# A change to a kernel

A Trainium2 kernel in raw Bass. Each change is traced through the code before it is run; then its result is given, and at the end why.

## The inputs

From the reference program:

~~~python
kernel_name = 'mk_sandwich_d1_jaxref_r4_f09347'
_drawn_inputs = setup_inputs
def setup_inputs(seed: int=0):
    np.random.seed(seed)
    _w = jnp.asarray
    def _L0_attn_setup():
        import jax, jax.numpy as jnp
        import numpy as np
        B, L, D, H = (4, 1024, 512, 16)
        HD = D // H
        EPS = 1e-09
        def phi(x):
            return jax.nn.elu(x) + 1.0
        key = jax.random.key(seed)
        k1, k2, k3 = jax.random.split(key, 3)
        x = jax.random.normal(k1, (B, L, D), dtype=jnp.float32)
        W_qkv = jax.random.normal(k2, (3 * D, D), dtype=jnp.float32) * D ** (-0.5)
        W_out = jax.random.normal(k3, (D, D), dtype=jnp.float32) * D ** (-0.5)
        return {'x': x, 'W_qkv': W_qkv, 'W_out': W_out}
    _L0_attn_in = _L0_attn_setup()
    def _L0_ffn_setup():
        import jax, jax.numpy as jnp
        import numpy as np
        GROUP_SIZE = 64
        def ternary_quant(w_fp32, g=GROUP_SIZE):
            w = w_fp32.astype(jnp.bfloat16)
            w_g = w.reshape(-1, g)
            scale = jnp.clip(jnp.mean(jnp.abs(w_g), axis=-1, keepdims=True), 1e-08, None)
            q = jnp.clip(jnp.round(w_g / scale), -1, 1)
            w_hat = (q * scale).reshape(w.shape)
            return w + jax.lax.stop_gradient(w_hat - w)
        def rms_norm(x):
            eps = jnp.finfo(x.dtype).eps.astype(jnp.float32)
            xf = x.astype(jnp.float32)
            inv = jax.lax.rsqrt(jnp.mean(xf * xf, axis=-1, keepdims=True) + eps)
            return (xf * inv).astype(x.dtype)
        key = jax.random.key(seed)
        k1, k2, k3 = jax.random.split(key, 3)
        B, S, D = (2, 512, 512)
        H = 4 * D
        x = jax.random.normal(k1, (B, S, D), dtype=jnp.float32).astype(jnp.bfloat16)
        w_gate_up = jax.random.normal(k2, (2 * H, D), dtype=jnp.float32) * 0.02
        w_proj = jax.random.normal(k3, (D, H), dtype=jnp.float32) * 0.02
        return {'x': x, 'w_gate_up': w_gate_up, 'w_proj': w_proj}
    _L0_ffn_in = _L0_ffn_setup()
    _d = {'L0_attn_x': _L0_attn_in['x'], 'L0_attn_W_qkv': _L0_attn_in['W_qkv'], 'L0_attn_W_out': _L0_attn_in['W_out'], 'L0_ffn_w_gate_up': _L0_ffn_in['w_gate_up'], 'L0_ffn_w_proj': _L0_ffn_in['w_proj']}
    _x0 = _d['L0_attn_x']
    _d['L0_attn_x'] = jax.random.normal(jax.random.fold_in(jax.random.key(seed), 1), (4, 1024, 512), dtype=_x0.dtype)
    del _x0
    return _d
def setup_inputs(seed=0):
    import zlib
    import numpy as np
    out = dict(_drawn_inputs(seed))
    spreads = {}
    factors = {}
    for name, (base, spread) in spreads.items():
        noise = np.random.default_rng([zlib.crc32(name.encode()), seed]).standard_normal(out[name].shape)
        drawn = base * np.exp(spread * noise) if base else spread * noise
        out[name] = jnp.asarray(drawn.astype(out[name].dtype))
    for name, factor in factors.items():
        out[name] = (out[name] * factor).astype(out[name].dtype)
    return out
~~~

## The kernel

This version passes the check below. Parts that the changes do not touch are left out, as marked.

~~~python
from contextlib import ExitStack
import concourse.bass as bass
from concourse import mybir
F32 = mybir.dt.float32
F32R = mybir.dt.float32r
BF16 = mybir.dt.bfloat16
FP16 = mybir.dt.float16
ALU = mybir.AluOpType
ACT = mybir.ActivationFunctionType
AX_X = mybir.AxisListType.X
P = 128
# ... lines 12 to 23 stand in the diff
    FF = w_proj.shape[1]
    KD = D // P
    N = 512
    NT = N // P
    NC = B * L // N
    NG = 3 * KD
    MT = FF // P
# ... lines 31 to 33 left out
    BEHIND = 4
# ... lines 35 to 38 left out
    with ctx:
# ... lines 40 to 42 left out
        def sb(name, shape, dt, offset=None):
            size = 1
            for n in shape[1:]:
                size *= n
            size *= 2 if dt in (BF16, FP16) else 4
            at = place["at"] if offset is None else offset
            if offset is None:
                place["at"] = at + (size + 31) // 32 * 32
                assert place["at"] <= limit, (name, place["at"], limit)
            return nc.alloc_sbuf_tensor_at(name, shape, dt, offset=at)
        def sem(name):
            return ctx.enter_context(nc.semaphore(name))
# ... lines 55 to 84 left out
        x3t_b = sb("x3t_b", [P, 2, KD, N], FP16)
        xnt_b = sb("xnt_b", [P, 2, KD, N], F32R, at_wproj)
        outt_b = sb("outt_b", [P, 2, KD, N], F32R, at_wproj + 2 * MT * D)
        x1_b = sb("x1_b", [P, NT, D], F32, at_sets + 4 * NT * D)
# ... lines 89 to 97 left out
        def hid_of(f, part, m):
            return hid_b[m][:, part] if f == 1 else hid[:, part, m % HR]
        def ht_of(f):
            return ht_b if f == 1 else ht
        def acc_of(f):
            return acc_b if f == 1 else acc
        ident_f = sb("ident_f", [P, P], F32)
        ident_b = sb("ident_b", [P, P], BF16)
        unit_b = sb("unit_b", [P, P], BF16)
        diag = sb("diag", [P, 2, P], BF16)
        row_max = sb("row_max", [P, MT, 2], F32)
        row_bound = sb("row_bound", [P, MT], F32)
        shrink = sb("shrink", [P, MT], F32)
        grow = sb("grow", [P, MT], F32)
        columns = sb("columns", [P, 2 + 2 * NT], F32)
        ones, mhalf = columns[:, 0:1], columns[:, 1:2]
# ... lines 114 to 128 left out
        BATCHES = [("gu", 0), ("gu", 1)]
        for i in range(MT // 2):
            BATCHES += [("gu", m) for m in (2 * i + 2, 2 * i + 3) if m < MT] + [("proj", i)]
        NBATCH = len(BATCHES)
        GU_AT = {m: BATCHES.index(("gu", m)) for m in range(MT)}
        PROJ_AT = {i: BATCHES.index(("proj", i)) for i in range(MT // 2)}
        TURNED = {0: [2], 1: [3], 2: [4], 3: [5]}
        for m in range(BEHIND, MT):
            n = TURNED[m - 1][-1] + 1
            TURNED[m] = [n, n + 1] if m % 2 == 0 else [n]
        assert TURNED[MT - 1] == [NBATCH - 1]
        QW = 2 * N
        QG = QW // GROUP
        RAW = 3
        PARTS = 1
# ... lines 144 to 150 stand in the diff
        RING_PLACES += [q_place(4 + i, at_outt + 4 * (2 + i) * QW) for i in range(2)]
        PLACES = [RING_PLACES[b % RING] for b in range(NBATCH)]
        ps = [ctx.enter_context(nc.psum_tensor(f"bank{b}", [P, N], F32)) for b in range(8)]
        setup_done = sem("setup_done")
        raw_a_in = [sem(f"raw_a_in{i}") for i in range(KD + 1)]
        raw_q_in = [sem(f"raw_q_in{i}") for i in range(RAW)]
# ... lines 157 to 161 left out
        q_scale = sem("q_scale")
        q_rec = sem("q_rec")
        q_y = sem("q_y")
        q_clip = sem("q_clip")
        q_tern = sem("q_tern")
        q_wh = sem("q_wh")
        q_diff = sem("q_diff")
# ... lines 169 to 174 stand in the diff
        q_out = sem("q_out")
        passed_pool, passed_dve = sem("passed_pool"), sem("passed_dve")
        x0_in = [sem(f"x0_in{t}") for t in range(NT)]
        x_loaded = sem("x_loaded")
        xres_loaded = sem("xres_loaded")
# ... lines 180 to 198 left out
        att_hi, att_lo = sem("att_hi"), sem("att_lo")
# ... lines 200 to 214 left out
        def at(per_chunk, c, i):
            return per_chunk * c + (i + 1)
        def ffn(f):
            return (FF_SECOND, 0) if f == 1 else (FF_MAIN, f - (f > 1))
# ... lines 219 to 234 left out
        def wait_group_read(eng, c, g):
            j, part = divmod(g, 3)
            if part == 2:
                eng.wait_ge(kv_done, at(KD, c, j))
            else:
                eng.wait_ge(phi_act, at(2 * KD, c, 2 * j + part))
        def weight_tiles(first, last):
            for r in range(first, last):
                bank = ps[4 + r if r < 4 else r % 4]
                if r < NG:
                    j, part = divmod(r, 3)
# ... lines 246 to 273 left out
        def _(sp):
# ... lines 275 to 280 left out
            def load_halves(first, last):
                for n in range(first, last):
                    if n >= RAW:
                        sp.wait_ge(q_wb, n - RAW + 1)
                    src = half_source(n // 2, n % 2)
                    dst = raw_q[:, n % RAW]
                    if len(src.shape) == 3:
                        dst = dst.rearrange("p (r e) -> p r e", e=P)
                    sp.dma_start(dst, src).then_inc(raw_q_in[n % RAW], 16)
            for t in range(NT):
                sp.dma_start(xn[:, t], x_ch[0][:, t]).then_inc(x0_in[t], 16)
            for i in range(KD + 1):
                load_raw(i)
            load_halves(0, RAW)
            sp.wait_ge(t1_done, KD)
            sp.dma_start(xn[:], x_ch[1]).then_inc(x_loaded, 16)
            sp.dma_start(x1[:], x_ch[0]).then_inc(xres_loaded, 16)
            load_halves(RAW, 12)
            sp.wait_ge(att_hi, 2 * KD)
            sp.wait_ge(att_lo, 2 * KD)
            sp.dma_start(x1_b[:], x_ch[1]).then_inc(xres_loaded, 16)
            load_halves(12, 22)
            sp.wait_ge(x1_ready, 2 * NT)
            sp.dma_start(out_ch[1], x1_b[:]).then_inc(kept_x1, 16)
            load_halves(22, 26)
            sp.wait_ge(t3_done, 2 * KD)
            sp.dma_start(xn[:], x_ch[2]).then_inc(x_loaded, 16)
            load_halves(26, 2 * NBATCH)
            sp.wait_ge(y_ready, NT)
# ... lines 310 to 324 left out
            def step(s, do):
# ... lines 326 to 328 left out
                if do.early:
                    sp.wait_ge(att_hi, KD * (s + 1))
                    sp.wait_ge(att_lo, KD * (s + 1))
# ... lines 332 to 338 left out
        def _(pe):
# ... lines 340 to 378 left out
            def group(s, g, start=False):
                j, part = divmod(g, 3)
# ... lines 381 to 388 left out
            def transpose_x1(f, wait_bank, tiles=range(KD), first_bank=0):
# ... lines 390 to 396 left out
            def gate_up_unit(bank, x, m, which):
                first_row = which * FF + m * P
                for n in range(2 * KD):
                    part, k = divmod(n, KD)
# ... lines 401 to 471 left out
            def project_att(s, t, bank=None):
                bank = ps[t] if bank is None else bank
                n = 0
                for part_o, w in ((0, wout_hi), (0, wout_lo), (1, wout_hi)):
                    for k in range(KD):
                        last = pe.matmul(bank[:], outt_of(s, part_o)[:, k, t * P:(t + 1) * P], w[:, k],
                                         start=(n == 0), stop=(n == 3 * KD - 1))
                        n += 1
                last.then_inc(out_done, 1)
# ... lines 481 to 500 left out
            def step(s, do):
# ... lines 502 to 517 left out
                for m in range(MT):
# ... lines 519 to 523 left out
                    if do.early and E_OUT <= m < E_OUT + NT:
                        t = m - E_OUT
                        if t == 0:
                            pe.wait_ge(q["h_done"], MT * c + E_OUT)
                            pe.wait_ge(att_hi, KD * (s + 1))
                            pe.wait_ge(att_lo, KD * (s + 1))
# ... lines 530 to 573 left out
            def attention_of_second():
                pe.wait_ge(xt_hi, 2 * KD)
                pe.wait_ge(xt_lo, 2 * KD)
                for g in range(NG):
# ... lines 578 to 581 left out
                    group(1, g, start=True)
                    if g == 6:
                        pe.wait_ge(att_hi, KD)
                        pe.wait_ge(att_lo, KD)
                        for t in range(NT):
# ... lines 587 to 597 stand in the diff
                        transpose_half(b, i)
                for m in range(BEHIND):
                    unit(0, m, 0)
# ... lines 601 to 606 stand in the diff
                    first, last = TURNED[m][0], TURNED[m][-1]
                    project(0, m - BEHIND)
                    unit(0, m, 0)
                    transpose_half(first, 0)
                    unit(0, m, 1)
                    if last > first:
                        transpose_half(first, 1)
                    unit(1, m - BEHIND, 0)
# ... lines 615 to 618 left out
                for m in range(MT, MT + BEHIND):
# ... lines 620 to 623 left out
                    if k == 0:
                        pe.wait_ge(q_out, 2 * NBATCH)
# ... lines 626 to 636 left out
            def attention_of_third():
# ... lines 638 to 669 left out
                pe.wait_ge(att_hi, 3 * KD)
                pe.wait_ge(att_lo, 3 * KD)
                for t in range(NT):
                    pe.wait_ge(fin_x, at(NT, 1, t))
                    project_att(2, t)
            def start():
                attention_of_first()
# ... lines 677 to 683 stand in the diff
        def _(act):
            def split_weights(first, last):
                for r, bank, hi, _, cols in weight_tiles(first, last):
                    act.wait_ge(wa_t, r + 1)
                    act.activation(hi[:, :, cols], bank[:].rearrange("p (k n) -> p k n", k=KD), ACT.Copy).then_inc(wa_hi, 1)
            def cast(b):
                wb = PLACES[b][0]
                if b >= RING:
                    act.wait_ge(q_t, 2 * (b - RING + 1))
# ... lines 693 to 696 left out
                for i in range(2):
                    n = 2 * b + i
                    act.wait_ge(raw_q_in[n % RAW], 16 * (n // RAW + 1))
                    act.activation(wb[:, i * N:(i + 1) * N], raw_q[:, n % RAW], ACT.Copy).then_inc(q_wb, 1)
            def put_half(b, i):
# ... lines 702 to 706 left out
                else:
                    if n == 0 and i == 0:
                        act.wait_ge(qkv_done, 2 * NG)
                    act.wait_ge(q_grow, n + 1)
                    act.activation(half_place(b, i), src, ACT.Copy,
                                   scale=grow[:, 2 * n + i:2 * n + i + 1]).then_inc(q_out, 1)
            def turn(b):
                kind, m = BATCHES[b]
                if kind == "gu":
                    act.wait_ge(q_shrink, m // 2 + 1)
                    if m >= 2:
                        act.wait_ge(q_t, 2 * (GU_AT[m - 2] + 1))
                    act.activation(diag[:, m % 2], unit_b[:], ACT.Copy, scale=shrink[:, m:m + 1]).then_inc(q_diag, 1)
            def turn_and_cast(b):
                if b + 2 < NBATCH:
                    turn(b + 2)
                if b + RING < NBATCH:
                    cast(b + RING)
            def split_x(c, tiles=range(KD), bank=lambda k: ps[k]):
                for k in tiles:
                    act.wait_ge(t1_done, at(KD, c, k))
                    act.activation(xnt_of(c)[:, 0, k], bank(k)[:], ACT.Copy).then_inc(xt_hi, 1)
            def features(s, j, start=False):
                tq, tk, tr, ts = sets_of(s)
                for part, (te, trl) in enumerate(((tq, tr), (tk, ts))):
# ... lines 732 to 738 left out
                    if part == 0 and not (start and s == 0 and j < 2):
                        act.wait_ge(att_lo, KD * s + j - 1)
                    act.activation(trl[:, j % 2], qkv_bank(start, g)[:], ACT.Relu).then_inc(relu_act, 1)
                    act.activation(te[:, j % 2], qkv_bank(start, g)[:], ACT.Exp).then_inc(phi_act, 1)
            def out_hi(s, j):
                act.wait_ge(att_out, at(KD, s, j))
                if j == 0 and s == 2:
                    act.wait_ge(FF_SECOND["pr_done"], MT // 2)
                if j == 0 and s == 3:
                    act.wait_ge(FF_SECOND["pr_done"], MT)
                if j == 0 and s > 3:
                    act.wait_ge(out_done, NT * s)
                act.activation(outt_of(s, 0)[:, j], sets_of(s)[2][:, j % 2], ACT.Copy).then_inc(att_hi, 1)
            def x3_hi(f, tiles=range(KD), first_bank=0, x=x3t):
                for i, k in enumerate(tiles):
                    act.wait_ge(t3_done, at(KD, f, k))
                    act.activation(x[:, 0, k], ps[first_bank + i][:], ACT.Copy).then_inc(x3t_hi, 1)
            def hidden_gate(s, m, single=MT):
# ... lines 757 to 767 left out
                act.activation(ht_of(f)[:, m % 2], pair_bank(f, m, 0, single)[:], ACT.Silu,
                               scale=1.0 / SCALE3).then_inc(q["silu_done"], 1)
            def hidden_hi(s, m):
# ... lines 771 to 773 left out
                if f == 1:
                    if m == 0:
                        act.wait_ge(att_lo, 2 * KD)
# ... lines 777 to 780 left out
                    if m == 3 * MT // 4:
                        act.wait_ge(q_t, 2 * NBATCH)
# ... lines 783 to 789 left out
                act.activation(hid_of(f, 0, m), ht_of(f)[:, m % 2], ACT.Copy).then_inc(q["h_hi"], 1)
            def hidden_square(s, m):
# ... lines 792 to 794 left out
                act.wait_ge(q["h_lo"], at(MT, c, m))
                if m == 0 and f > 1:
                    act.wait_ge(ss_done, f)
                act.activation(acc_of(f)[:] if m == 0 else h, h, ACT.Square, scale=grow[:, m:m + 1]).then_inc(q["sq_done"], 1)
# ... lines 799 to 802 left out
            def close(s, do):
                if do.next:
                    act.wait_ge(qkv_done, NG * (s + 1))
                    for k in range(KD):
                        act.wait_ge(t1_done, at(KD, s + 1, k))
                        act.activation(xnt[:, 0, k], ps[k][:], ACT.Copy).then_inc(xt_hi, 1)
            def step(s, do):
# ... lines 810 to 813 left out
                for m in range(MT):
                    hidden(s, m, do.single)
                    if do.early and E_OUT <= m < E_OUT + NT:
                        t = m - E_OUT
                        act.wait_ge(out_done, at(NT, s, t))
                        act.activation(o_last[:, t], ps[2 + t % 2][:], ACT.Copy).then_inc(o_kept, 1)
# ... lines 820 to 822 left out
                    if m in (3, 5) and do.att:
                        out_hi(s, 1 + m // 2)
                close(s, do)
            def start():
                split_weights(0, 4)
                split_x(0)
                split_weights(4, 4 * KD)
                features(0, 0, True), features(0, 1, True), split_x(1)
                out_hi(0, 0), features(0, 2, True), out_hi(0, 1), features(0, 3, True)
                cast(0), cast(1), out_hi(0, 2), features(1, 0, True)
# ... lines 833 to 841 stand in the diff
                    turn_and_cast(b), hidden_square(1, m)
                x3_hi(1, first_bank=4, x=x3t_b)
                for m in range(BEHIND, MT):
                    first, last, n = TURNED[m][0], TURNED[m][-1], m - BEHIND
                    hidden_gate(1, m), put_half(first, 0)
# ... lines 847 to 856 left out
                for m in range(MT, MT + BEHIND):
                    n = m - BEHIND
                    hidden_gate(2, n), hidden_square(2, n - 1), split_x(2, (m - MT,), lambda k: ps[3]), hidden_hi(2, n)
                hidden_square(2, MT - 1)
                features(2, 0, True), features(2, 1, True), out_hi(2, 0), features(2, 2, True)
                out_hi(2, 1), features(2, 3, True), out_hi(2, 2)
                act.wait_ge(qkv_done, 3 * NG)
                split_x(3, bank=lambda k: ps[4 + k])
                out_hi(2, 3)
            start()
# ... lines 867 to 875 stand in the diff
            def part(a, i):
                return a[:, i * QW // PARTS:(i + 1) * QW // PARTS].rearrange("p (g e) -> p g e", e=GROUP)
            def spread(a, i):
                groups = a[:, i * QG // PARTS:(i + 1) * QG // PARTS]
                return groups.unsqueeze(2).to_broadcast([P, QG // PARTS, GROUP])
            def divide(b):
# ... lines 882 to 888 stand in the diff
                for i in range(PARTS):
                    pool.tensor_tensor(part(yq, i), part(yq, i), spread(gsc[:, b % RING], i), ALU.mult).then_inc(q_wh, 1)
            def rstd(which, c):
                q = LN[which]
                pool.wait_ge(q["var_s"], 2 * (c + 1))
                pool.tensor_tensor(q["rstd"][:], q["var"][:], mhalf[:].to_broadcast([P, NT]), ALU.pow).then_inc(q["rstd_s"], 1)
                pool.wait_ge(q["rstd_s"], c + 1)
                pool.tensor_tensor(q["nb"][:], q["nm"][:], q["rstd"][:], ALU.mult).then_inc(q["nb_s"], 1)
                pool.wait_ge(q["nb_s"], c + 1)
                own_instruction(pool)
            def norm_x(c):
                rstd("1", c)
                for t in range(NT):
                    pool.tensor_scalar(xn[:, t], xn[:, t], LN["1"]["rstd"][:, t:t + 1], LN["1"]["nb"][:, t:t + 1],
                                       ALU.mult, ALU.add).then_inc(xn1_ready, 1)
            def numden(s, j):
# ... lines 905 to 908 left out
                pool.tensor_tensor(tk[:, d], tq[:, d], ts[:, d], ALU.mult).then_inc(den_mul, 1)
                pool.wait_ge(den_mul, at(KD, s, j))
                own_instruction(pool)
                pool.tensor_scalar(tk[:, d], tk[:, d], 1.0, EPS_ATT, ALU.mult, ALU.add).then_inc(den_ready, 1)
                pool.wait_ge(kvc_done, at(KD, s, j))
                pool.tensor_tensor(tq[:, d], tq[:, d], tr[:, d], ALU.mult).then_inc(num_ready, 1)
            def scale_back_and_divide(b):
# ... lines 916 to 922 stand in the diff
            def finish_x1_rows(f, x1=x1):
                for t in range(NT):
                    pool.wait_ge(ln2_x, at(NT, f, t))
                    own_instruction(pool)
                    pool.tensor_scalar(x1[:, t], x1[:, t], 1.0, LN["2"]["nb"][:, t:t + 1], ALU.mult, ALU.add).then_inc(x1_ready, 1)
            def norm_x1(s, x1=x1, early=False):
                f = s - 1
                rstd("3", f)
# ... lines 931 to 940 left out
                for t in range(NT):
                    pool.tensor_scalar(xn[:, t], x1[:, t], LN["3"]["rstd"][:, t:t + 1], LN["3"]["nb"][:, t:t + 1],
                                       ALU.mult, ALU.add).then_inc(xn3_ready, 1)
            def add_square(f, m):
                q, c = ffn(f)
                acc = acc_of(f)
                if m >= 1:
                    pool.wait_ge(q["sq_done"], at(MT, c, m))
                    if m > 1:
                        pool.wait_ge(q["acc_done"], (MT - 1) * c + m - 1)
                    pool.tensor_tensor(acc[:], acc[:], ht_of(f)[:, m % 2], ALU.add).then_inc(q["acc_done"], 1)
            def close(s, do):
# ... lines 953 to 965 left out
                for t in range(NT):
                    pool.wait_ge(fin_x, at(NT, f, t))
                    own_instruction(pool)
                    pool.tensor_scalar(y[:, t], x1_of[:, t], 1.0, LN["f"]["nb"][:, t:t + 1], ALU.mult, ALU.add).then_inc(y_ready, 1)
            def step(s, do):
                if do.att:
                    finish_x1(s - 1), numden(s, 0), norm_x1(s), numden(s, 1), numden(s, 2), numden(s, 3)
                for m in range(MT):
                    add_square(s - 1, m)
                    if m == 9 and do.next:
                        norm_x(s + 1)
                    if do.early and m == E_ADD:
                        finish_x1(s, x1_last)
                    if do.early and m == E_NORM:
                        norm_x1(s + 1, x1=x1_last, early=True)
# ... lines 981 to 1007 stand in the diff
            start()
            run_steps(pool, step)
        @block.vector
        def _(dve):
            def split_weights(first, last):
                for r, bank, hi, lo, cols in weight_tiles(first, last):
                    dve.wait_ge(wa_hi, r + 1)
                    dve.tensor_tensor(lo[:, :, cols], bank[:].rearrange("p (k n) -> p k n", k=KD),
                                      hi[:].bitcast(F32)[:, :, cols], ALU.subtract).then_inc(wa_lo, 1)
            def scale(b):
                if b < NBATCH:
                    scale_sums(b), scale_rest(b)
# ... lines 1020 to 1057 stand in the diff
                if b >= NBATCH:
                    return
                wb, yq = PLACES[b]
                dve.wait_ge(q_wh, PARTS * (b + 1))
                dve.tensor_tensor(yq[:], yq[:], wb[:], ALU.subtract).then_inc(q_diff, 1)
            def stats(which, c, src, wait):
# ... lines 1064 to 1072 left out
                dve.tensor_scalar(q["nm"][:], q["mv"][:, :, 0], -1.0, None, ALU.mult).then_inc(q["var_s"], 1)
                if which == "f":
                    dve.wait_ge(ss_read, c + 1)
                    dve.tensor_tensor(q["var"][:], q["mv"][:, :, 1], ss_eps[c == 1], ALU.add).then_inc(q["var_s"], 1)
                else:
                    eps = EPS_LN * (D // HEADS) if which == "2" else EPS_LN
                    scale = SCALE3 ** -2 if which == "3" else 1.0
                    dve.tensor_scalar(q["var"][:], q["mv"][:, :, 1], eps, scale, ALU.add, ALU.mult).then_inc(q["var_s"], 1)
# ... lines 1081 to 1091 left out
            def front_features(s, j):
                tq, tk, tr, ts = sets_of(s)
                d = j % 2
                dve.wait_ge(phi_act, at(2 * KD, s, 2 * j))
                dve.scalar_tensor_tensor(tq[:, d], tq[:, d], 1.0, tr[:, d], ALU.min, ALU.add).then_inc(phiq, 1)
                dve.wait_ge(phi_act, at(2 * KD, s, 2 * j + 1))
                dve.scalar_tensor_tensor(tk[:, d], tk[:, d], 1.0, ts[:, d], ALU.min, ALU.add).then_inc(phik, 1)
            def front_products(s, j, start=False):
                tq, tk, tr, ts = sets_of(s)
                d = j % 2
                dve.wait_ge(qkv_done, at(NG, s, 3 * j + 2))
                dve.wait_ge(phiq, at(KD, s, j))
                dve.wait_ge(phik, at(KD, s, j))
                dve.tensor_tensor(tr[:, d], tk[:, d], qkv_bank(start, 3 * j + 2)[:], ALU.mult).then_inc(kv_done, 1)
            def front_sums(s, j, odd):
# ... lines 1107 to 1112 left out
                dve.tensor_tensor_scan(ts[:, d], one, tk[:, d], carry[:, 1, j:j + 1] if odd else 0.0,
                                       ALU.mult, ALU.add).then_inc(kc_done, 1)
                dve.wait_ge(kv_done, at(KD, s, j))
                dve.tensor_tensor_scan(tr[:, d], one, tr[:, d], carry[:, 0, j:j + 1] if odd else 0.0,
                                       ALU.mult, ALU.add).then_inc(kvc_done, 1)
# ... lines 1118 to 1121 left out
            def back_reciprocal(s, j):
                tq, tk, tr, ts = sets_of(s)
                d = j % 2
                dve.wait_ge(den_ready, at(KD, s, j))
                dve.reciprocal(tk[:, d], tk[:, d]).then_inc(rec_done, 1)
            def back_output(s, j):
                tq, tk, tr, ts = sets_of(s)
                d = j % 2
                dve.wait_ge(num_ready, at(KD, s, j))
                dve.wait_ge(rec_done, at(KD, s, j))
                dve.wait_ge(carry_done, 2 * KD * s + 2 * (j + 1))
                dve.tensor_tensor(tr[:, d], tq[:, d], tk[:, d], ALU.mult).then_inc(att_out, 1)
            def back_lo(s, j):
                tq, tk, tr, ts = sets_of(s)
                d = j % 2
                dve.wait_ge(att_hi, at(KD, s, j))
                dve.tensor_tensor(outt_of(s, 1)[:, j], tr[:, d], outt_of(s, 0).bitcast(F32)[:, j], ALU.subtract).then_inc(att_lo, 1)
# ... lines 1139 to 1141 left out
            def stats_att(s, first_bank=0):
                stats("2", s, lambda t: ps[first_bank + t][:], lambda t: dve.wait_ge(out_done, at(NT, s, t)))
            def add_ln2(f, x1=x1, o=lambda t: ps[t][:]):
                dve.wait_ge(xres_loaded, 16 * (f + 1))
                dve.wait_ge(LN["2"]["rstd_s"], f + 1)
                for t in range(NT):
                    dve.scalar_tensor_tensor(x1[:, t], o(t), LN["2"]["rstd"][:, t:t + 1], x1[:, t],
                                             ALU.mult, ALU.add).then_inc(ln2_x, 1)
            def stats_x1(f, x1=x1):
                stats("3", f, lambda t: x1[:, t], lambda t: dve.wait_ge(x1_ready, at(NT, f, t)))
            def x3_lo(f, tiles=range(KD), first_bank=0, x=x3t):
                for i, k in enumerate(tiles):
                    dve.wait_ge(x3t_hi, at(KD, f, k))
                    dve.tensor_tensor(x[:, 1, k], ps[first_bank + i][:], x[:, 0, k], ALU.subtract).then_inc(x3t_lo, 1)
# ... lines 1156 to 1158 left out
            def hidden_value(f, m, single=MT):
                q, c = ffn(f)
                h = ht_of(f)[:, m % 2]
                dve.wait_ge(q["silu_done"], at(MT, c, m))
                dve.wait_ge(q["up_done"], at(MT, c, m))
                dve.tensor_tensor(h, h, pair_bank(f, m, 1, single)[:], ALU.mult).then_inc(q["h_done"], 1)
            def hidden_lo(f, m):
                q, c = ffn(f)
                dve.wait_ge(q["h_hi"], at(MT, c, m))
                dve.tensor_tensor(hid_of(f, 1, m), ht_of(f)[:, m % 2], hid_of(f, 0, m), ALU.subtract).then_inc(q["h_lo"], 1)
            def split_x(c, tiles=range(KD), bank=lambda k: ps[k]):
                x = xnt_of(c)
                for k in tiles:
                    dve.wait_ge(xt_hi, at(KD, c, k))
                    dve.tensor_tensor(x[:, 1, k], bank(k)[:], x[:].bitcast(F32)[:, 0, k], ALU.subtract).then_inc(xt_lo, 1)
            def read_square_sums(f):
                dve.wait_ge(ss_done, f + 1)
                dve.tensor_scalar(ss_eps[f == 1], ps[3][:, 0:NT], EPS_LN / FF,
                                  EPS_LN * EPS_RMS * SCALE_H ** 2, ALU.mult, ALU.add).then_inc(ss_read, 1)
            def add_final(f, x1=x1, first_bank=4):
                dve.wait_ge(LN["f"]["rstd_s"], f + 1)
                for t in range(NT):
                    dve.scalar_tensor_tensor(x1[:, t], ps[first_bank + t][:], LN["f"]["rstd"][:, t:t + 1], x1[:, t],
                                             ALU.mult, ALU.add).then_inc(fin_x, 1)
# ... lines 1183 to 1226 left out
            def tile(s, j):
                d = (s, j + 1) if j < KD - 1 else (s + 1, 0)
                back_reciprocal(s, j)
                front_features(*d), front_products(*d, True)
                back_output(s, j)
                front_sums(*d, d[0] % 2 == 1)
                back_lo(s, j)
            def start():
                stats_x(0)
                split_weights(0, 4)
# ... lines 1237 to 1271 stand in the diff
                        dve.wait_ge(FF_MAIN["pr_done"], MT)
                def before_second(t):
                    if t == 0:
# ... lines 1275 to 1281 stand in the diff
                        stats("f", 0, lambda t: ps[4 + t][:], before_first)
                add_final(0)
                front_features(2, 0), read_square_sums(1), front_products(2, 0, True), front_sums(2, 0, False)
                tile(2, 0), tile(2, 1), stats_x(3), tile(2, 2)
                split_x(3, bank=lambda k: ps[4 + k])
                stats("f", 1, lambda t: ps[t][:], before_second)
                back_reciprocal(2, 3)
                dve.wait_ge(back_x1, 16)
                add_final(1, first_bank=0)
# ... lines 1291 to 1314 left out
~~~

## The check

Each version is built for the chip and then run in the instruction-level simulator with its race detector on. The run must end, and the outputs must be finite and agree with the reference within bounds. A version can fail by a data race, a semaphore race, a deadlock, NaN or inf, wrong values, a read of memory that it has not written, or a refusal by the build. The simulator fills memory that was never written with NaN and refuses most reads of bytes that still belong to an earlier tile.

## Change 1, to the kernel above

~~~diff
--- before.py
+++ after.py
@@ -12,12 +12,12 @@
 EPS_LN = 1e-5
 EPS_ATT = 1e-9
 EPS_RMS = 2.0 ** -23
-ROUND = 1.5 * 2.0 ** 23
+GROUP = 64
+ROUND = 1.5 * 2.0 ** 23 / GROUP
 SCALE3 = 256.0
-UNIT = 2.0 ** -12
+UNIT = 2.0 ** -12 * GROUP ** 2
 SCALE_H = SCALE3 * UNIT
 LEADING_BIT = 2.0 ** 23 + 1.0
-GROUP = 64
 HEADS = 16
 def sandwich_kernel(nc, x_in, w_qkv, w_out, w_gu, w_proj, out):
     B, L, D = x_in.shape
@@ -144,7 +144,7 @@
         RING = 6
         raw_q = sb("raw_q", [P, RAW, N], F32)
         gsc = sb("gsc", [P, RING, QG], BF16)
-        grs = sb("grs", [P, RING, QG], F32)
+        grs = sb("grs", [P, RING, QG, 2], F32)
         def q_place(i, offset):
             return (sb(f"wb{i}", [P, QW], BF16, offset), sb(f"yq{i}", [P, QW], BF16, offset + 2 * QW))
         RING_PLACES = [q_place(i, at_xnt + 4 * i * QW) for i in range(4)]
@@ -169,6 +169,7 @@
         q_t = sem("q_t")
         q_max = sem("q_max")
         q_bound = sem("q_bound")
+        q_power = sem("q_power")
         q_shrink = sem("q_shrink")
         q_grow = sem("q_grow")
         q_diag = sem("q_diag")
@@ -587,11 +588,6 @@
                             project_att(0, t)
                 pe.wait_ge(ln2_x, NT)
                 transpose_x1(0, lambda k: None)
-                pe.wait_ge(att_hi, 2 * KD)
-                pe.wait_ge(att_lo, 2 * KD)
-                for t in range(NT):
-                    wait_group_read(pe, 1, 8 + t)
-                    project_att(1, t, ps[4 + t])
             def feed_forward_of_both():
                 for b in (0, 1):
                     for i in range(2):
@@ -601,6 +597,12 @@
                     transpose_half(TURNED[m][0], 0)
                     unit(0, m, 1)
                     transpose_half(TURNED[m][0], 1)
+                    if m == 0:
+                        pe.wait_ge(att_hi, 2 * KD)
+                        pe.wait_ge(att_lo, 2 * KD)
+                        for t in range(NT):
+                            wait_group_read(pe, 1, 8 + t)
+                            project_att(1, t, ps[4 + t])
                 pe.wait_ge(ln2_x, 2 * NT)
                 transpose_x1(1, lambda k: None, first_bank=4)
                 for m in range(BEHIND, MT):
@@ -677,7 +679,7 @@
                 attention_of_second()
                 feed_forward_of_both()
                 attention_of_third()
-            pe.wait_ge(setup_done, 8)
+            pe.wait_ge(setup_done, 9)
             start()
             run_steps(pe, step)
         @block.scalar
@@ -833,9 +835,9 @@
                 cast(2), out_hi(0, 3), features(1, 1, True)
                 cast(3), out_hi(1, 0), features(1, 2, True)
                 cast(4), out_hi(1, 1), features(1, 3, True)
-                cast(5), out_hi(1, 2), x3_hi(0), out_hi(1, 3), turn(0), turn(1)
-                for b in (0, 1):
-                    put_half(b, 0), put_half(b, 1), turn_and_cast(b)
+                cast(5), turn(0), turn(1), out_hi(1, 2), x3_hi(0)
+                put_half(0, 0), put_half(0, 1), turn_and_cast(0), out_hi(1, 3)
+                put_half(1, 0), put_half(1, 1), turn_and_cast(1)
                 for m in range(BEHIND):
                     b = TURNED[m][0]
                     hidden_gate(1, m), put_half(b, 0), hidden_hi(1, m), put_half(b, 1)
@@ -867,9 +869,9 @@
             run_steps(act, step)
         @block.gpsimd
         def _(pool):
-            for n, (t, v) in enumerate(((ident_f, 0.0), (ident_b, 0.0), (unit_b, 0.0), (ones, 1.0), (mhalf, -0.5))):
+            for n, (t, v) in enumerate(((ident_f, 0.0), (ident_b, 0.0), (unit_b, 0.0), (ones, 1.0), (mhalf, -0.5), (grs, GROUP * 1e-8))):
                 pool.memset(t[:], v).then_inc(setup_done, 1)
-            pool.wait_ge(setup_done, 5)
+            pool.wait_ge(setup_done, 6)
             for t, v in ((ident_f, 1.0), (ident_b, 1.0), (unit_b, UNIT)):
                 pool.affine_select(out=t[:], in_=t[:], compare_op=ALU.not_equal, fill=v, base=0,
                                    pattern=[[-1, P]], channel_multiplier=1).then_inc(setup_done, 1)
@@ -882,7 +884,16 @@
                 wb, yq = PLACES[b]
                 pool.wait_ge(q_rec, b + 1)
                 for i in range(PARTS):
-                    pool.tensor_tensor(part(yq, i), part(wb, i), spread(grs[:, b % RING], i), ALU.mult).then_inc(q_y, 1)
+                    pool.tensor_tensor(part(yq, i), part(wb, i), spread(grs[:, b % RING, :, 0], i), ALU.mult).then_inc(q_y, 1)
+            def row_power(i):
+                pair = slice(2 * i, 2 * i + 2)
+                bound, power, rest = row_bound[:, pair], grow[:, pair], shrink[:, pair]
+                pool.wait_ge(q_bound, i + 1)
+                pool.tensor_scalar(power, bound, LEADING_BIT, None, ALU.mult).then_inc(q_power, 1)
+                pool.wait_ge(q_power, 2 * i + 1)
+                pool.tensor_tensor(rest, power, bound, ALU.subtract).then_inc(q_power, 1)
+                pool.wait_ge(q_power, 2 * i + 2)
+                pool.tensor_tensor(power, power, rest, ALU.subtract).then_inc(q_grow, 1)
             def scale_back(b):
                 yq = PLACES[b][1]
                 pool.wait_ge(q_tern, b + 1)
@@ -916,7 +927,15 @@
                 if b + 2 < NBATCH:
                     scale_back(b + 2)
                 if b + 4 < NBATCH:
-                    divide(b + 4)
+                    power_and_divide(b + 4)
+            def power_and_divide(b):
+                divide(b)
+                if BATCHES[b][0] == "gu" and BATCHES[b][1] % 2 == 1:
+                    row_power(BATCHES[b][1] // 2)
+            def hidden_lo(f, m):
+                q, c = ffn(f)
+                pool.wait_ge(q["h_hi"], at(MT, c, m))
+                pool.tensor_tensor(hid_of(f, 1, m), ht_of(f)[:, m % 2], hid_of(f, 0, m), ALU.subtract).then_inc(q["h_lo"], 1)
             def finish_x1(f, x1=x1):
                 rstd("2", f)
                 finish_x1_rows(f, x1)
@@ -981,27 +1000,33 @@
                 close(s, do)
             def start():
                 norm_x(0), numden(0, 0), norm_x(1), numden(0, 1), numden(0, 2), numden(0, 3)
-                numden(1, 0), numden(1, 1), finish_x1(0), numden(1, 2), norm_x1(1), numden(1, 3)
-                divide(0), divide(1), scale_back(0), divide(2), scale_back(1), divide(3)
-                scale_back(2), divide(4), rstd("2", 1), scale_back(3), divide(5), finish_x1_rows(1, x1_b)
+                numden(1, 0), divide(0), numden(1, 1), rstd("2", 0), finish_x1_rows(0)
+                divide(1), row_power(0), scale_back(0), norm_x1(1), numden(1, 2), divide(2), scale_back(1)
+                numden(1, 3), divide(3), row_power(1), scale_back(2), divide(4), scale_back(3), divide(5)
                 for m in range(BEHIND):
                     b = TURNED[m][0]
+                    scale_back(b + 2)
+                    if m == 0:
+                        rstd("2", 1)
                     if m == 1:
+                        finish_x1_rows(1, x1_b)
+                    if m == 2:
                         norm_x1(2, x1_b)
-                    scale_back(b + 2), divide(b + 4), add_square(0, m)
+                    power_and_divide(b + 4), add_square(0, m)
                 for m in range(BEHIND, MT):
-                    b = TURNED[m][0]
-                    scale_back_and_divide(b)
-                    add_square(0, m)
+                    b, n = TURNED[m][0], m - BEHIND
+                    scale_back_and_divide(b), hidden_lo(1, n), add_square(0, m)
                     if TURNED[m][-1] > b:
                         scale_back_and_divide(b + 1)
-                    add_square(1, m - BEHIND)
-                    if m == 11:
+                    if n > 0:
+                        add_square(1, n - 1)
+                    if m == MT - 1:
                         norm_x(2)
                 for m in range(MT - BEHIND, MT):
+                    hidden_lo(1, m), add_square(1, m - 1)
                     if m == MT - 1:
                         rstd("f", 0)
-                    add_square(1, m)
+                add_square(1, MT - 1)
                 close(1, Step(1))
                 numden(2, 0), numden(2, 1), norm_x(3), numden(2, 2), numden(2, 3)
                 close(2, Step(2))
@@ -1020,38 +1045,35 @@
             def scale_sums(b):
                 if b < NBATCH:
                     dve.wait_ge(q_wb, 2 * (b + 1))
-                    dve.tensor_reduce(grs[:, b % RING], PLACES[b][0][:].rearrange("p (g e) -> p g e", e=GROUP), AX_X, ALU.add,
+                    dve.tensor_reduce(grs[:, b % RING, :, 0], PLACES[b][0][:].rearrange("p (g e) -> p g e", e=GROUP), AX_X, ALU.add,
                                       apply_absolute_value=True).then_inc(q_sum, 1)
             def scale_rest(b):
                 if b >= NBATCH:
                     return
-                sums, scales = grs[:, b % RING], gsc[:, b % RING]
+                scales = gsc[:, b % RING]
                 dve.wait_ge(q_sum, b + 1)
-                dve.tensor_scalar(scales, sums, 1.0 / GROUP, 1e-8, ALU.mult, ALU.max).then_inc(q_scale, 1)
+                dve.tensor_reduce(scales, grs[:, b % RING], AX_X, ALU.max).then_inc(q_scale, 1)
                 dve.wait_ge(q_scale, b + 1)
-                dve.reciprocal(sums, scales).then_inc(q_rec, 1)
+                dve.reciprocal(grs[:, b % RING, :, 0], scales).then_inc(q_rec, 1)
                 kind, m = BATCHES[b]
                 if kind == "gu":
                     dve.tensor_reduce(row_max[:, m], scales.rearrange("p (h g) -> p h g", h=2), AX_X, ALU.max).then_inc(q_max, 1)
                     if m % 2 == 1:
-                        row_scales(m // 2)
-            def row_scales(i):
+                        dve.wait_ge(q_max, m + 1)
+                        dve.tensor_reduce(row_bound[:, m - 1:m + 1], row_max[:, m - 1:m + 1], AX_X, ALU.mult).then_inc(q_bound, 1)
+            def row_shrink(i):
                 pair = slice(2 * i, 2 * i + 2)
-                bound, power, rest = row_bound[:, pair], grow[:, pair], shrink[:, pair]
-                dve.wait_ge(q_max, 2 * (i + 1))
-                dve.tensor_tensor(bound, row_max[:, pair, 0], row_max[:, pair, 1], ALU.mult).then_inc(q_bound, 1)
-                dve.wait_ge(q_bound, 2 * i + 1)
-                dve.scalar_tensor_tensor(rest, bound, LEADING_BIT, bound, ALU.mult, ALU.subtract).then_inc(q_bound, 1)
-                dve.wait_ge(q_bound, 2 * i + 2)
-                dve.scalar_tensor_tensor(power, bound, LEADING_BIT, rest, ALU.mult, ALU.subtract).then_inc(q_grow, 1)
                 dve.wait_ge(q_grow, i + 1)
-                dve.reciprocal(rest, power).then_inc(q_shrink, 1)
+                dve.reciprocal(shrink[:, pair], grow[:, pair]).then_inc(q_shrink, 1)
+            def shrink_turned(b):
+                if b < NBATCH and BATCHES[b][0] == "gu" and BATCHES[b][1] % 2 == 1:
+                    row_shrink(BATCHES[b][1] // 2)
             def ternary(b):
                 if b >= NBATCH:
                     return
                 y = PLACES[b][1][:]
                 dve.wait_ge(q_y, PARTS * (b + 1))
-                dve.tensor_scalar(y, y, 1.0, -1.0, ALU.min, ALU.max).then_inc(q_clip, 1)
+                dve.tensor_scalar(y, y, 1.0 / GROUP, -1.0 / GROUP, ALU.min, ALU.max).then_inc(q_clip, 1)
                 dve.wait_ge(q_clip, b + 1)
                 dve.tensor_scalar(y, y, ROUND, ROUND, ALU.add, ALU.subtract).then_inc(q_tern, 1)
             def diff(b):
@@ -1237,35 +1259,34 @@
                 split_x(0)
                 split_weights(4, 4 * KD)
                 front(0, 0, False, True), stats_x(1)
-                tile(0, 0), split_x(1), tile(0, 1), tile(0, 2), tile(0, 3), tile(1, 0)
+                tile(0, 0), split_x(1), tile(0, 1), tile(0, 2), tile(0, 3)
+                scale(0), tile(1, 0), scale(1)
                 stats_att(0)
-                back_reciprocal(1, 1), add_ln2(0), front_features(1, 2), front_products(1, 2, True)
-                back_output(1, 1), front_sums(1, 2, True), back_lo(1, 1)
+                back_reciprocal(1, 1), front_features(1, 2), front_products(1, 2, True), ternary(0)
+                back_output(1, 1), front_sums(1, 2, True)
+                add_ln2(0), back_lo(1, 1), row_shrink(0)
                 stats_x1(0)
-                tile(1, 2)
-                back_reciprocal(1, 3), back_output(1, 3), x3_lo(0), back_lo(1, 3)
-                scale(0), scale(1), ternary(0), scale(2), ternary(1), diff(0), scale(3), ternary(2), diff(1)
-                stats_att(1, 4)
-                scale(4), ternary(3), diff(2)
-                add_ln2(1, x1_b, lambda t: ps[4 + t][:])
-                scale(5)
+                scale(2), tile(1, 2), ternary(1), diff(0), scale(3)
+                back_reciprocal(1, 3), x3_lo(0), back_output(1, 3), row_shrink(1), ternary(2), back_lo(1, 3)
+                diff(1), scale(4), ternary(3), diff(2), scale(5)
                 for m in range(BEHIND):
                     b = TURNED[m][0]
                     hidden_value(0, m), diff(b + 1), hidden_lo(0, m), ternary(b + 2)
                     if m == 0:
+                        stats_att(1, 4)
+                    if m == 1:
+                        add_ln2(1, x1_b, lambda t: ps[4 + t][:])
+                    if m == 2:
                         stats_x1(1, x1_b)
-                    if m == BEHIND - 1:
-                        x3_lo(1, first_bank=4, x=x3t_b)
-                    scale(b + 4)
+                    shrink_turned(b + 3), scale(b + 4)
+                x3_lo(1, first_bank=4, x=x3t_b)
                 for m in range(BEHIND, MT):
                     n, b = m - BEHIND, TURNED[m][0]
-                    twice = TURNED[m][-1] > b
                     hidden_value(0, m), diff(b + 1), hidden_lo(0, m), ternary(b + 2)
-                    if twice:
-                        scale(b + 4), hidden_value(1, n), diff(b + 2), hidden_lo(1, n), ternary(b + 3), scale(b + 5)
-                    else:
-                        hidden_value(1, n), scale_sums(b + 4), hidden_lo(1, n), scale_rest(b + 4)
-                    if m == 9:
+                    shrink_turned(b + 3), scale(b + 4), hidden_value(1, n)
+                    if TURNED[m][-1] > b:
+                        diff(b + 2), ternary(b + 3), shrink_turned(b + 4), scale(b + 5)
+                    if m == MT - 2:
                         stats_x(2)
                 def before_first(t):
                     if t == 0:
@@ -1275,7 +1296,7 @@
                         dve.wait_ge(FF_SECOND["pr_done"], MT)
                 for m in range(MT, MT + BEHIND):
                     n = m - BEHIND
-                    hidden_value(1, n), split_x(2, (m - MT,), lambda k: ps[3]), hidden_lo(1, n)
+                    hidden_value(1, n), split_x(2, (m - MT,), lambda k: ps[3])
                     if m == MT + 1:
                         read_square_sums(0)
                     if m == MT + 2:
~~~

### Trace

1. The hunks, in order.
 - Constants: `GROUP` moved up, `ROUND` divided by 64, `UNIT` multiplied by 64².
 - `grs` gains a last axis of 2.
 - New semaphore `q_power`.
 - PE: the att waits and `project_att(1, t, ps[4 + t])` move from the end of `attention_of_second` into the m == 0 trip of the feed-forward.
 - PE waits `setup_done` 9 instead of 8.
 - ACT start: `turn(0), turn(1)` move ahead of `out_hi(1, 2)`, and `out_hi(1, 3)` moves behind `turn_and_cast(0)`.
 - Pool: a sixth memset (`grs`), a strided `grs` read in `divide`, new `row_power`, `power_and_divide` and `hidden_lo`, and a reordered start.
 - DVE: the scale becomes a max-reduce, the bound a mult-reduce, `row_shrink` is split off, the clip is ±1/64, and start is reordered.

2. Constants. Are the values still right? `grs[..., 0]` holds the sum S of 64 magnitudes and `grs[..., 1]` holds 64e-8. The max is 64·scale, and its reciprocal is 1/(64·scale). `divide` gives w/(64·scale), clipped to ±1/64. ROUND is 1.5·2^17, where the fp32 spacing is 2^-6 = 1/64, so the rounding lands on multiples of 1/64. Multiplying by `gsc` = 64·scale returns q·scale. The bound is a product of two such scales, 4096 times larger, so `grow` is 4096 times larger and `shrink` 4096 times smaller. `UNIT` is 4096 times larger, so `diag` is unchanged, and `SCALE_H = SCALE3 * UNIT` follows the larger `grow` in `read_square_sums`. Consistent.

3. `grs` memory. It grows from 6·16·4 = 384 to 768 bytes per partition, which is small. Who writes slot 1 before the first max-reduce? The Pool memset, counted in `setup_done`. Six memsets plus three selects make 9, and PE waits 9. DVE reaches `scale(0)` after `split_weights`, which waits `wa_hi` from ACT, which waits `wa_t` from PE. That chain orders the memset ahead of the DVE uses.

4. `row_power`. Pool waits `q_bound` i+1; DVE now gives one increment per pair. `q_power` goes 2i+1, 2i+2 with a wait after each step, and `q_grow` goes up by one per pair. `row_shrink(i)` waits `q_grow` i+1, then overwrites `shrink`, whose earlier value the last Pool instruction has read. Arithmetic: fl(b·(2^23+1)), minus b, subtracted from the first, the same leading-bit trick. `own_instruction` is not used there and its body is left out. The operands are SBUF, which Pool may use.

5. PE move. `project_att(1)` previously waited `att_hi` and `att_lo` at 8 before the first `transpose_half`. Did that also cover the x3 reads of banks 0 to 3? In the old DVE order `x3_lo(0)` preceded `back_lo(1, 3)`, so yes. Now `diff(0)` comes before `x3_lo(0)` on DVE. Whether `transpose_half` has its own wait on `x3t_lo` stands in left-out lines, so this stays open.

6. ACT start, run by hand. The new order is:
 `cast(5), turn(0), turn(1), out_hi(1, 2), x3_hi(0)`
 `put_half(0, 0), put_half(0, 1), turn_and_cast(0), out_hi(1, 3)`.
 First trips: `turn(0)` needs `q_shrink` 1, from `row_shrink(0)`. DVE issues that after `back_lo(1, 1)`, which needs `out_hi(1, 1)`, earlier on ACT. `row_shrink(0)` needs `row_power(0)`, which needs `scale(1)`, ahead of `stats_att(0)`. It closes.
 `turn(2)` inside `turn_and_cast(0)`: batch 2 is ("gu", 2), so it needs `q_shrink` 2 and `q_t` 2. `row_shrink(1)` stands on DVE before `back_lo(1, 3)` and after `back_output(1, 3)`; neither needs `out_hi(1, 3)`. That closes too.

7. The other half of `turn_and_cast(0)`: `if b + RING < NBATCH: cast(b + RING)`. RING = 6, and NBATCH = 2 + 14 + 8 = 24 for MT = 16 (the pairs beyond m = 15 add no gu), so `cast(6)` runs. It takes n = 12 and 13 and waits `raw_q_in[n % RAW]` at `16 * (n // RAW + 1)`: for n = 12 and RAW = 3 that is `raw_q_in[0]` ≥ 80. Who raises it? Only `load_halves` in the SP block prints an increment. The loads n = 0, 3, 6, 9 bring it to 64, and the fifth is n = 12.

8. When does SP issue n = 12? The SP program, which the diff does not touch:
 `load_halves(RAW, 12)`
 `sp.wait_ge(att_hi, 2 * KD)`
 `sp.wait_ge(att_lo, 2 * KD)`
 `sp.dma_start(x1_b[:], x_ch[1])`
 `load_halves(12, 22)`.
 KD = 512/128 = 4, so SP waits for `att_hi` ≥ 8 before n = 12. `att_hi` rises by one per `out_hi`: four for s = 0, then `out_hi(1, 0)`, `(1, 1)`, `(1, 2)` make 7. The eighth is `out_hi(1, 3)`, now standing on ACT behind `turn_and_cast(0)`.

9. Can anything break that ring? ACT sits at `act.wait_ge(raw_q_in[0], 80)` with `att_hi` at 7. The Trainium skill calls the ScalarE queue strict FIFO, so `out_hi(1, 3)` cannot pass the wait. SP sits at `att_hi` ≥ 8 and its later `dma_start` is behind that wait. DVE would stop at `back_lo(1, 3)`, which waits `att_hi` 8, and so never raises `att_lo` to 8 either. In the old ACT order `out_hi(1, 3)` came before `turn(0)` and every `turn_and_cast`, so SP was released before `cast(6)` asked for half 12. The ring is ACT → SP → ACT, and no value of the data or of timing avoids it.

10. Remaining places, briefly. Pool's `hidden_lo` for f = 1 reads SBUF tiles and waits `h_hi`; `add_square(1, n - 1)` follows one trip behind, and `sq_done` needs that `h_lo`. No ring shows in the printed lines. The strided `grs[:, b % RING, :, 0]` steps within a partition. The max-reduce into BF16 keeps one element and adds nothing.

11. Weighing. The open bank question of step 5 depends on unseen lines, and it would concern a write by PE near `x3_lo(0)`. The ring of steps 7 to 9 is met on every schedule: ACT waits for raw half 12, which SP loads only after the eighth `att_hi`, which ACT issues afterwards. The forecast is a run that stops with ACT, SP, DVE and then PE all waiting.

Verdict before the run: it deadlocks (chance of passing: 3 in 100).

### Result

The version deadlocked.

~~~text
DeadlockException: Deadlock detected!
simulate(): machine quiescent with 28 timeline(s) still parked — deadlock:
  core 0 I-10097: parked on SemWait { wait: SyncWait { sync_type: semaphore, id: 174, ant_name: Some("att_hi"), wait_mode: sem_ge_imm, wait_value: Some(8), wait_reg: None }, receive_overhead_ns: 7 }
  core 0 I-176: parked on SemWait { wait: SyncWait { sync_type: semaphore, id: 174, ant_name: Some("att_hi"), wait_mode: sem_ge_imm, wait_value: Some(8), wait_reg: None }, receive_overhead_ns: 0 }
  core 0 I-6839: parked on SemWait { wait: SyncWait { sync_type: semaphore, id: 122, ant_name: Some("raw_q_in0"), wait_mode: sem_ge_imm, wait_value: Some(80), wait_reg: None }, receive_overhead_ns: 8 }
[cut]
~~~

## Trying a fix

Steps 7 to 9 already found this. Wait value 80 on `raw_q_in0` is ACT's in `cast(6)`; value 8 on `att_hi` is what SP needs before half 12. The cut list does not name each entry's engine. The repair must put `out_hi(1, 3)` before `cast(6)`.

~~~diff
--- before.py
+++ after.py
@@ -837,5 +837,5 @@
                 cast(4), out_hi(1, 1), features(1, 3, True)
                 cast(5), turn(0), turn(1), out_hi(1, 2), x3_hi(0)
-                put_half(0, 0), put_half(0, 1), turn_and_cast(0), out_hi(1, 3)
+                put_half(0, 0), put_half(0, 1), out_hi(1, 3), turn_and_cast(0)
                 put_half(1, 0), put_half(1, 1), turn_and_cast(1)
                 for m in range(BEHIND):
~~~

`out_hi(1, 3)` waits for `att_out` 8, whose DVE and Pool predecessors need nothing from `turn_and_cast(0)`. It then raises `att_hi` to 8, DVE's `back_lo(1, 3)` raises `att_lo` to 8, and SP can load half 12. Later gates at halves 22 and 26 also close by hand. No count or space changes. The deadlock may have hidden a race over `outt_b`, a bank or the Pool's `hidden_lo`; those left-out waits are the main risk. Chance of passing: 66 in 100.

The patched version passed the check.

The run confirms that issuing `out_hi(1, 3)` before `cast(6)` cures the ring; the patched version was not run on a chip. The try says "The repair must put `out_hi(1, 3)` before `cast(6)`", which is too strong. SP could instead load halves 12 and 13, both of which `cast(6)` takes, before its wait: they need `q_wb` ≥ 10 and ≥ 11, which casts 0 to 5 give. Half 12 alone would leave ACT waiting for half 13. The patch gives up `turn(2)` and `cast(6)` ahead of `out_hi(1, 3)`. The forecast's risk over left-out waits was a guess, and no such race showed.

## Why change 1 failed

The rule comes from the code: an engine queue must not wait for a DMA whose issuing queue, ahead of that DMA, waits for an increment that stands later on the first queue. The SP lines are the same in the starting kernel, where `out_hi(1, 3)` preceded every `turn_and_cast`. The Trainium skill states that ScalarE is strict FIFO, so a chip would hang too (not run).

The trace in hindsight. Steps 7 to 9 decided it, and they hold. In step 6, "neither needs `out_hi(1, 3)`" holds for `row_shrink(1)` and `back_output(1, 3)` but not for `back_lo(1, 3)`, whose `att_hi` wait step 9 gives. Step 5 rested on left-out lines about `transpose_half` and `x3t_lo`; the patched version keeps the PE move and passes, so no such fault shows in the simulator, though that settles nothing about the chip.

To carry over. When work is moved ahead of a signalling instruction on one engine, list the DMAs that work waits for and check that the queue issuing them does not wait, ahead of them, for that signal or for anything that needs it. Count the semaphore values at each piece that the moved work takes.
